# A change to a kernel

A Trainium2 kernel in Tile. Each change is traced through the code before it is run; then its result is given, and at the end why.

## The inputs

From the reference program:

~~~python
kernel_name = 'mk_adj_resnorm_d2_adj_512_b98d68'
def setup_inputs(seed: int = 0):
    np.random.seed(seed)
    _w = jnp.asarray
    def _rec_inputs():
        import jax
        import jax.numpy as jnp
        _gk = jax.random.key(seed)
        x = -0.0002928 + 1 * jax.random.normal(jax.random.fold_in(_gk, 1), (32, 512, 512), jnp.float32)
        _a = jax.random.bernoulli(jax.random.fold_in(_gk, 2), 0.0625, (512, 512))
        _a = jnp.logical_or(_a, jnp.swapaxes(_a, -1, -2))
        _a = jnp.logical_or(_a, jnp.eye(512, dtype=bool))
        _af = _a.astype(jnp.float32)
        adj = _af
        return x, adj
    x, adj = _rec_inputs()
    def _L0_gnn_setup():
        import jax, jax.numpy as jnp
        import numpy as np
        B, N, D = (4, 2048, 512)
        H, HD = (8, 64)
        key = jax.random.key(seed)
        ks = jax.random.split(key, 6)
        x = jax.random.normal(ks[0], (B, N, D), dtype=jnp.float32)
        adj = (jax.random.uniform(ks[1], (N, N)) < 0.1).astype(jnp.float32)
        adj = jnp.maximum(adj, jnp.eye(N, dtype=jnp.float32))
        s = 0.02
        Wq = jax.random.normal(ks[2], (D, H * HD), dtype=jnp.float32) * s
        Wk = jax.random.normal(ks[3], (D, H * HD), dtype=jnp.float32) * s
        Wv = jax.random.normal(ks[4], (D, H * HD), dtype=jnp.float32) * s
        bq = jnp.zeros((H * HD,), dtype=jnp.float32)
        bk = jnp.zeros((H * HD,), dtype=jnp.float32)
        bv = jnp.zeros((H * HD,), dtype=jnp.float32)
        return {'x': x, 'adj': adj, 'Wq': Wq, 'bq': bq, 'Wk': Wk, 'bk': bk, 'Wv': Wv, 'bv': bv}
    _L0_gnn_all = _L0_gnn_setup()
    _L0_gnn_in = {k: v for k, v in _L0_gnn_all.items() if k in ('Wq', 'bq', 'Wk', 'bk', 'Wv', 'bv', )}
    del _L0_gnn_all
    def _L1_gnn_setup():
        import jax, jax.numpy as jnp
        import numpy as np
        B, N, D, O = (8, 4096, 512, 512)
        key = jax.random.key(seed)
        k1, k2, k3, k4 = jax.random.split(key, 4)
        x = jax.random.normal(k1, (B, N, D), dtype=jnp.float32)
        adj = jax.random.uniform(k2, (N, N), dtype=jnp.float32)
        weight = jax.random.normal(k3, (D, O), dtype=jnp.float32) * 0.02
        bias = jax.random.normal(k4, (O,), dtype=jnp.float32) * 0.02
        return {'x': x, 'adj': adj, 'weight': weight, 'bias': bias}
    _L1_gnn_all = _L1_gnn_setup()
    _L1_gnn_in = {k: v for k, v in _L1_gnn_all.items() if k in ('weight', 'bias', )}
    del _L1_gnn_all
    return {
        "x": x,
        "adj": adj,
        "L0_gnn_Wq": _L0_gnn_in["Wq"],
        "L0_gnn_bq": _L0_gnn_in["bq"],
        "L0_gnn_Wk": _L0_gnn_in["Wk"],
        "L0_gnn_bk": _L0_gnn_in["bk"],
        "L0_gnn_Wv": _L0_gnn_in["Wv"],
        "L0_gnn_bv": _L0_gnn_in["bv"],
        "L1_gnn_weight": _L1_gnn_in["weight"],
        "L1_gnn_bias": _L1_gnn_in["bias"],
    }
~~~

## The kernel

This version passes the check below.

~~~python
from contextlib import ExitStack
import concourse.bass as bass
import concourse.tile as tile
from concourse import mybir
from concourse.masks import make_identity
from concourse._compat import with_exitstack
FP = mybir.dt.float32
FR = mybir.dt.float32r
I32 = mybir.dt.int32
U8 = mybir.dt.uint8
AF = mybir.ActivationFunctionType
ALU = mybir.AluOpType
AX = mybir.AxisListType
EPS = 1e-5
NEG = -1.0e9
P = 128
HD = 64
FACTORS = {1: ("A11", "B11"), 2: ("A12", "B21"), 3: ("S4", "B22"), 4: ("A22", "T4"),
           5: ("S1", "T1"), 6: ("S2", "T2"), 7: ("S3", "T3")}
ORDER = (1, 5, 6, 7, 2, 3, 4)
A_AT = {"A11": 0, "A12": 1, "A21": 2, "S3": 2, "A22": 3, "S1": 4, "S2": 5, "S4": 6}
B_AT = {"B11": 0, "B21": 1, "B12": 2, "T3": 2, "B22": 3, "T1": 4, "T2": 5, "T4": 6}
SQ = 32
XIN = 4
GROUP = 4
BOUND = 1.0e20
def load_row(nc, pool, v, name):
    t = pool.tile([P, v.shape[0]], FP, name=name)
    nc.sync.dma_start(t, bass.AP(tensor=v.tensor, offset=v.offset, ap=[[0, P], [1, v.shape[0]]]))
    return t
def load_col(nc, pool, v, name):
    t = pool.tile([P, v.shape[0] // P], FP, name=name)
    nc.sync.dma_start(t, v.rearrange("(c p) -> p c", p=P))
    return t
def load_weight(pool, w, name, queue):
    t = pool.tile([P, w.shape[0] // P, w.shape[1]], FP, name=name)
    queue.dma_start(t, w.rearrange("(c p) f -> p c f", p=P))
    return t
@with_exitstack
def general_kernel(ctx: ExitStack, tc, x, adj, Wq, bq, Wk, bk, Wv, bv, W1, b1, out):
    nc = tc.nc
    B, N, D = x.shape
    H = Wq.shape[1] // HD
    NB, DB = N // P, D // P
    root = float(HD) ** 0.5
    consts = ctx.enter_context(tc.tile_pool(name="g_consts", bufs=1))
    work = ctx.enter_context(tc.tile_pool(name="g_work", bufs=1))
    psum = ctx.enter_context(tc.tile_pool(name="g_psum", bufs=1, space=bass.MemoryType.PSUM))
    ident = consts.tile([P, P], FP, name="g_ident")
    make_identity(nc, ident)
    eps = consts.tile([P, 1], FP, name="g_eps")
    nc.gpsimd.memset(eps, EPS)
    wq = load_weight(consts, Wq, "g_wq", nc.scalar)
    wk = load_weight(consts, Wk, "g_wk", nc.sync)
    wv = load_weight(consts, Wv, "g_wv", nc.scalar)
    w1 = load_weight(consts, W1, "g_w1", nc.scalar)
    bq_c = load_col(nc, consts, bq, "g_bq")
    bk_c = load_col(nc, consts, bk, "g_bk")
    bv_r = load_row(nc, consts, bv, "g_bv")
    b1_r = load_row(nc, consts, b1, "g_b1")
    adj_s = consts.tile([P, NB, N], FP, name="g_adj")
    nc.sync.dma_start(adj_s, adj.rearrange("(c p) m -> p c m", p=P))
    mask = consts.tile([P, NB, N], FP, name="g_mask")
    nc.vector.tensor_scalar(mask, adj_s, 0.0, NEG * root, op0=ALU.is_equal, op1=ALU.mult)
    def transpose(dst, src):
        for c in range(NB):
            pt = psum.tile([P, NB, P], FP, name="g_pt")
            for m in range(NB):
                nc.tensor.transpose(pt[:, m, :], src[:, c, m * P:(m + 1) * P], ident)
            nc.vector.tensor_copy(dst[:, :, c * P:(c + 1) * P], pt)
    def product(dst, left, right, bias=None, col=None):
        for r in range(NB):
            pm = psum.tile([P, N], FP, name="g_pm")
            for d in range(DB):
                nc.tensor.matmul(pm, left[:, d, r * P:(r + 1) * P], right[:, d, :],
                                 start=(d == 0), stop=(d == DB - 1))
            if bias is not None:
                nc.vector.tensor_add(dst[:, r, :], pm, bias)
            elif col is not None:
                nc.vector.tensor_scalar(dst[:, r, :], pm, col[:, r:r + 1], None, op0=ALU.add)
            else:
                nc.vector.tensor_copy(dst[:, r, :], pm)
    def norm(rows):
        stat = work.tile([P, NB, 2], FP, name="g_stat")
        for c in range(NB):
            st = work.tile([P, nc.vector.BN_STATS_DIM], FP, name="g_bnst")
            nc.vector.bn_stats(st, rows[:, c, :])
            nc.vector.bn_aggr(stat[:, c, :], st)
        rstd = work.tile([P, NB], FP, name="g_rstd")
        nc.scalar.activation(rstd, stat[:, :, 1], AF.Sqrt, bias=eps)
        nc.vector.reciprocal(rstd, rstd)
        for c in range(NB):
            nc.vector.tensor_scalar(rows[:, c, :], rows[:, c, :], stat[:, c, 0:1], rstd[:, c:c + 1],
                                    op0=ALU.subtract, op1=ALU.mult)
    adjT = consts.tile([P, NB, N], FP, name="g_adjT")
    transpose(adjT, adj_s)
    with tc.For_i(0, B, 1) as b:
        rows = work.tile([P, NB, D], FP, name="g_x")
        nc.sync.dma_start(rows, x[bass.ds(b, 1)].rearrange("o (c p) d -> p (o c) d", p=P))
        flip = work.tile([P, NB, N], FP, name="g_flip")
        transpose(flip, rows)
        q = work.tile([P, NB, N], FP, name="g_q")
        k = work.tile([P, NB, N], FP, name="g_k")
        v = work.tile([P, NB, D], FP, name="g_v")
        product(q, wq, flip, col=bq_c)
        product(k, wk, flip, col=bk_c)
        product(v, flip, wv, bias=bv_r)
        for c in range(NB):
            for h in range(H):
                lanes, hp = slice((h % 2) * HD, (h % 2 + 1) * HD), h // 2
                ps = psum.tile([P, N], FP, name="g_ps")
                nc.tensor.matmul(ps, q[lanes, hp, c * P:(c + 1) * P], k[lanes, hp, :], start=True, stop=True)
                neg = work.tile([P, N], FP, name="g_neg")
                nmax = work.tile([P, 1], FP, name="g_nmax")
                total = work.tile([P, 1], FP, name="g_sum")
                nc.vector.tensor_tensor_reduce(neg, ps, mask[:, c, :], scale=-1.0 / root, scalar=3.0e38,
                                               op0=ALU.add, op1=ALU.min, accum_out=nmax)
                e = work.tile([P, 1, N], FP, name="g_e")
                nc.scalar.activation(e[:, 0, :], neg, AF.Exp, bias=nmax, scale=-1.0, accum_out=total)
                pt = psum.tile([P, NB, P], FP, name="g_pt")
                for j in range(NB):
                    nc.tensor.transpose(pt[:, j, :], e[:, 0, j * P:(j + 1) * P], ident)
                et = work.tile([P, NB, P], FP, name="g_et")
                nc.vector.tensor_copy(et, pt)
                po = psum.tile([P, HD], FP, name="g_po")
                for j in range(NB):
                    nc.tensor.matmul(po, et[:, j, :], v[:, j, h * HD:(h + 1) * HD],
                                     start=(j == 0), stop=(j == NB - 1))
                nc.vector.reciprocal(total, total)
                att = work.tile([P, HD], FP, name="g_att")
                nc.vector.tensor_scalar(att, po, total, None, op0=ALU.mult)
                row = rows[:, c, h * HD:(h + 1) * HD]
                nc.vector.tensor_add(row, row, att)
        norm(rows)
        y = work.tile([P, NB, N], FP, name="g_flip")
        product(y, rows, adjT)
        for c in range(NB):
            nc.vector.tensor_add(rows[:, c, :], rows[:, c, :], b1_r)
        z = work.tile([P, NB, D], FP, name="g_v")
        product(z, y, w1)
        nc.vector.tensor_add(rows, rows, z)
        norm(rows)
        nc.sync.dma_start(out[bass.ds(b, 1)].rearrange("o (c p) d -> p (o c) d", p=P), rows)
def gnn_resnorm_kernel(tc, *args):
    nc = tc.nc
    with tc.tile_pool(name="verdict", bufs=1) as keep:
        verdict = keep.tile([1, 1], I32, name="verdict")
        fast_kernel(tc, verdict, *args)
        amiss = nc.values_load(verdict[0:1, 0:1], min_val=0, max_val=1,
                               skip_runtime_bounds_check_because="it is a comparison's result, 0 or 1")
        with tc.If(amiss > 0):
            general_kernel(tc, *args)
@with_exitstack
def fast_kernel(ctx: ExitStack, tc, verdict, x, adj, Wq, bq, Wk, bk, Wv, bv, W1, b1, out):
    nc = tc.nc
    B, N, D = x.shape
    H = Wq.shape[1] // HD
    HP = H // 2
    NB = N // P
    DB = D // P
    assert N == 512 and D == 512 and H * HD == D
    root = float(HD) ** 0.5
    consts = ctx.enter_context(tc.tile_pool(name="consts", bufs=1))
    work = ctx.enter_context(tc.tile_pool(name="work", bufs=2))
    psum = ctx.enter_context(tc.tile_pool(name="psum", bufs=1, space=bass.MemoryType.PSUM))
    ctx.enter_context(tc.manual_schedule())
    def bank(*shape):
        return psum.tile([P, *shape], FP, name="bank", tag="bank", bufs=8)
    X, IN = {}, {}
    half = N // 2
    def load(b):
        X[b] = work.tile([P, NB, D], FP, name="xT" if b == B - 1 > 1 else "xs", bufs=1 if b == B - 1 > 1 else 2)
        nc.sync.dma_start(X[b], x[b].rearrange("(c p) d -> p c d", p=P))
    def load_blocks(b):
        for c in range(NB):
            IN[b, c] = work.tile([P, D], FP, name="xin", bufs=XIN)
            nc.sync.dma_start(IN[b, c], x[b, c * P:(c + 1) * P, :])
    def load_squares(b):
        for d in range(DB):
            IN[b, d] = work.tile([P, N // SQ, SQ], FP, name="xin", bufs=XIN)
            for i in range(P // SQ):
                cols = x[b, :, d * P + i * SQ:d * P + (i + 1) * SQ]
                nc.sync.dma_start(IN[b, d][i * SQ:(i + 1) * SQ, :, :], cols.rearrange("(j r) f -> r j f", r=SQ))
    def load_factors(w, name):
        t = consts.tile([P, 7, 2, half], FP, name=name)
        for s in range(2):
            nc.sync.dma_start(t[:, 2 * s:2 * s + 2, :, :].rearrange("p a c f -> p (a c) f"),
                              w[:, s * half:(s + 1) * half].rearrange("(c p) f -> p c f", p=P))
        return t
    load_blocks(0)
    wq = load_factors(Wq, "wq")
    bq_c = load_col(nc, consts, bq, "bq_c")
    wk = load_factors(Wk, "wk")
    bk_c = load_col(nc, consts, bk, "bk_c")
    adj_s = work.tile([P, NB, N], FP, name="yT", bufs=1)
    nc.sync.dma_start(adj_s, adj.rearrange("(c p) m -> p c m", p=P))
    wv = load_factors(Wv, "wv")
    bv_r = load_row(nc, consts, bv, "bv_r")
    if B > 1:
        load_squares(1)
    load(0)
    w1 = load_factors(W1, "w1")
    b1_r = load_row(nc, consts, b1, "b1_r")
    if B > 1:
        load(1)
    ident = consts.tile([P, P], FP, name="ident")
    make_identity(nc, ident)
    ones = consts.tile([P, 1], FP, name="ones")
    nc.gpsimd.memset(ones, 1.0)
    fold = consts.tile([P, SQ], FP, name="fold")
    nc.gpsimd.tensor_add(fold, ident[:, 0:SQ], ident[:, SQ:2 * SQ])
    for i in (2, 3):
        nc.gpsimd.tensor_add(fold, fold, ident[:, i * SQ:(i + 1) * SQ])
    eps = consts.tile([P, 1], FP, name="eps")
    nc.gpsimd.memset(eps, EPS)
    sums = consts.tile([P, NB, GROUP], FP, name="sums")
    inverses = consts.tile([P, NB, GROUP], FP, name="inverses")
    nc.gpsimd.memset(sums, 0.0)
    nc.gpsimd.memset(inverses, 0.0)
    adjT = consts.tile([P, NB, N], FR, name="adjT")
    inexact = consts.tile([P, NB], FP, name="inexact")
    gap = consts.tile([P, NB, N], U8, name="gap")
    def adjacency(c):
        pt = bank(NB, P)
        for m in range(NB):
            nc.tensor.transpose(pt[:, m, :], adj_s[:, c, m * P:(m + 1) * P], ident)
        nc.scalar.activation(adjT[:, :, c * P:(c + 1) * P], pt, AF.Copy)
        nc.vector.tensor_scalar(gap[:, :, c * P:(c + 1) * P], pt, 0.0, None, op0=ALU.is_equal)
    def look_for_low_half(c):
        kept = work.tile([P, N], FR, name="high")
        nc.scalar.activation(kept, adj_s[:, c, :], AF.Copy)
        cut = work.tile([P, N], FP, name="attT")
        nc.vector.tensor_tensor(cut, adj_s[:, c, :], kept.bitcast(FP), op=ALU.not_equal)
        nc.vector.tensor_reduce(inexact[:, c:c + 1], cut, axis=AX.X, op=ALU.add)
    XT, QT, KT, V = {}, {}, {}, {}
    def sum_weights(w, n):
        b11, b21, b12, b22, t1, t2, t4 = (w[:, i, :, :] for i in range(7))
        nc.vector.tensor_sub(*((t1, b12, b11), (b12, b22, b12), (t2, b22, t1), (t4, b21, t2))[n])
    def combine(w, bias):
        for n in range(4):
            sum_weights(w, n)
        width = bias.shape[1] // 2
        nc.vector.tensor_sub(bias[:, width:], bias[:, width:], bias[:, :width])
    def combine_rows(t):
        a11, a12, a21, _, s1, s2, s4 = (t[:, i, :, :] for i in range(7))
        nc.gpsimd.tensor_sub(s2, s1, a11)
        nc.gpsimd.tensor_sub(a21, a11, a21)
        nc.gpsimd.tensor_sub(s4, a12, s2)
    def x_transpose(b, c):
        if c == 0:
            XT[b] = work.tile([P, 7, 2, half], FP, name="xT", bufs=1)
        xt = XT[b]
        pt = bank(2, 2, P)
        for d in range(DB):
            nc.tensor.transpose(pt[:, d // 2, d % 2, :], IN[b, c][:, d * P:(d + 1) * P], ident)
        below, cols = c // 2, slice(c % 2 * P, (c % 2 + 1) * P)
        nc.scalar.activation(xt[:, 2 * below:2 * below + 2, :, cols], pt, AF.Copy)
        if below:
            nc.vector.tensor_add(xt[:, A_AT["S1"], :, cols], pt[:, 1, :, :], xt[:, A_AT["A21"], :, cols])
    def turn_squares(b, d):
        if d == 0:
            XT[b] = work.tile([P, 7, 2, half], FP, name="xT", bufs=1)
        xt = XT[b]
        nc.vector.transpose(xt[:, d // 2:d // 2 + 3:2, d % 2, :],
                            IN[b, d].rearrange("p j f -> p (j f)").rearrange("p (a n) -> p a n", a=2))
    def sum_rows(b):
        xt = XT[b]
        if b:
            nc.gpsimd.tensor_add(xt[:, A_AT["S1"], :, :], xt[:, A_AT["A21"], :, :], xt[:, A_AT["A22"], :, :])
        combine_rows(xt)
    def block_product(pm, t, w, i, turned=False):
        left, right = FACTORS[i]
        left, right = t[:, A_AT[left], :, :], w[:, B_AT[right], :, :]
        if turned:
            left, right = right, left
        for r in range(2):
            for d in range(2):
                nc.tensor.matmul(pm[:, r, :], left[:, d, r * P:(r + 1) * P], right[:, d, :],
                                 start=(d == 0), stop=(d == 1))
    def project(b, which, i):
        w, bias, store = {"q": (wq, bq_c, QT), "k": (wk, bk_c, KT), "v": (wv, bv_r, V)}[which]
        values = which == "v"
        if i == 1:
            store[b] = [work.tile([P, NB, half] if values else [P, 2, N], FP, name=which, bufs=3 if values else 2) for _ in range(2)]
        if values:
            c11, c12 = (t[:, 0:2, :] for t in store[b])
            c21, c22 = (t[:, 2:4, :] for t in store[b])
        else:
            c11, c12 = (t[:, :, 0:half] for t in store[b])
            c21, c22 = (t[:, :, half:] for t in store[b])
        pm = bank(2, half)
        block_product(pm, XT[b], w, i, turned=not values)
        add = nc.vector.tensor_add
        if i in (1, 5):
            out_, s = (c11, 0) if i == 1 else (c22, 1)
            if values:
                add(out_, pm, bias[:, None, s * half:(s + 1) * half].to_broadcast([P, 2, half]))
            else:
                for r in range(2):
                    nc.scalar.activation(out_[:, r, :], pm[:, r, :], AF.Identity,
                                         bias=bias[:, 2 * s + r:2 * s + r + 1])
        elif i == 6:
            add(c12, pm, c11)
        elif i == 7:
            add(c21, pm, c12)
            nc.gpsimd.tensor_add(c12, c12, c22)
            nc.gpsimd.tensor_add(c22, c22, c21)
        else:
            into = {2: c11, 3: c12, 4: c21}[i]
            add(into, pm, into)
    def flips(b):
        return [(turn_squares if b else x_transpose, b, c) for c in range(NB)] + [(sum_rows, b)] if b < B else []
    def projections(b):
        if b >= B:
            return []
        units = [(project, b, which, i) for which in "qkv" for i in ORDER]
        for n in (5, 12):
            units[n:n + 4] = units[n + 2:n + 4] + units[n:n + 2]
        return units
    STAT, RSTD, SHIFT, HIGH, LOW = {}, {}, {}, {}, {}
    def statistics(b, which, c):
        if b + which not in STAT:
            STAT[b + which] = work.tile([P, 2 * NB, 2], FP, name="stat", bufs=3)
            RSTD[b + which] = work.tile([P, 2 * NB], FP, name="rstd", bufs=3)
            SHIFT[b + which] = work.tile([P, 2 * NB], FP, name="shift", bufs=3)
        st = work.tile([P, nc.vector.BN_STATS_DIM], FP, name="bnst")
        nc.vector.bn_stats(st, X[b][:, c, :])
        nc.vector.bn_aggr(STAT[b + which][:, which * NB + c, :], st)
    def square_root(t, slots):
        nc.scalar.activation(RSTD[t][:, slots], STAT[t][:, slots, 1], AF.Sqrt, bias=eps)
    def invert_root(t, slots):
        rstd = RSTD[t][:, slots]
        nc.vector.reciprocal(rstd, rstd)
        nc.vector.scalar_tensor_tensor(SHIFT[t][:, slots], STAT[t][:, slots, 0], -1.0, rstd,
                                       op0=ALU.mult, op1=ALU.mult)
    def normalise(t, slot):
        row = X[t - slot // NB][:, slot % NB, :]
        nc.scalar.activation(row, row, AF.Identity, bias=SHIFT[t][:, slot:slot + 1],
                             scale=RSTD[t][:, slot:slot + 1])
    def split_high(b, d):
        if b == B - 2 and d > 1:
            both = work.tile([P, 2, NB, P], FR, name="k", bufs=2)
            high, low = both[:, 0, :, :], both[:, 1, :, :]
        else:
            high = work.tile([P, NB, P], FR, name="high")
            low = work.tile([P, NB, P], FR, name="low")
        HIGH[b, d], LOW[b, d] = high, low
        nc.scalar.activation(high, X[b][:, :, d * P:(d + 1) * P], AF.Copy)
    def split_low(b, d):
        cols = X[b][:, :, d * P:(d + 1) * P]
        nc.vector.tensor_sub(LOW[b, d], cols, HIGH[b, d].bitcast(FP))
        nc.gpsimd.tensor_add(cols, cols, b1_r[:, None, d * P:(d + 1) * P].to_broadcast([P, NB, P]))
    def split(b, d):
        split_high(b, d)
        split_low(b, d)
    def store(b, blocks=None):
        for c in blocks or ():
            nc.sync.dma_start(out[b, c * P:(c + 1) * P, :], X[b][:, c, :])
        if blocks is None:
            nc.sync.dma_start(out[b].rearrange("(c p) d -> p c d", p=P), X[b])
    def turn_over(b):
        store(b - 2)
        load(b)
    YT, MIX = {}, {}
    def aggregate(b, d):
        if d == 0:
            YT[b] = work.tile([P, 7, 2, half], FP, name="yT", bufs=1)
        yt = YT[b]
        pm = bank(2, half)
        parts = [part[:, m, :] for part in (LOW.pop((b, d)), HIGH.pop((b, d))) for m in range(NB)]
        for n, part in enumerate(parts):
            nc.tensor.matmul(pm.rearrange("p a n -> p (a n)"), part, adjT[:, n % NB, :],
                             start=(n == 0), stop=(n == 2 * NB - 1))
        nc.scalar.activation(yt[:, d // 2:d // 2 + 3:2, d % 2, :], pm, AF.Copy)
        if d >= 2:
            nc.vector.tensor_add(yt[:, A_AT["S1"], d % 2, :], pm[:, 1, :], yt[:, A_AT["A21"], d % 2, :])
        if d == DB - 1:
            combine_rows(yt)
    def split_rows(b, c):
        high = HIGH[b, c] = work.tile([P, D], FR, name="high")
        low = LOW[b, c] = work.tile([P, D], FR, name="low")
        row = X[b][:, c, :]
        nc.scalar.activation(high, row, AF.Copy)
        nc.vector.tensor_sub(low, row, high.bitcast(FP))
    def add_bias(b, c):
        nc.vector.tensor_add(X[b][:, c, :], X[b][:, c, :], b1_r)
    def aggregate_rows(b):
        yt = YT[b] = work.tile([P, 7, 2, half], FP, name="yT", bufs=1)
        banks = [bank(2, half) for _ in range(DB)]
        for c in range(NB):
            for d, pm in enumerate(banks):
                for part in (LOW[b, c], HIGH[b, c]):
                    nc.tensor.matmul(pm.rearrange("p a n -> p (a n)"), part[:, d * P:(d + 1) * P], adjT[:, c, :],
                                     start=(c == 0 and part is LOW[b, c]), stop=(c == NB - 1 and part is HIGH[b, c]))
        for d, pm in enumerate(banks):
            block = yt[:, d // 2:d // 2 + 3:2, d % 2, :]
            if d % 2:
                nc.vector.tensor_copy(block, pm)
            else:
                nc.scalar.activation(block, pm, AF.Copy)
            if d >= 2:
                nc.vector.tensor_add(yt[:, A_AT["S1"], d % 2, :], pm[:, 1, :], yt[:, A_AT["A21"], d % 2, :])
        combine_rows(yt)
    def convolve(b, i):
        pm = bank(2, half)
        block_product(pm, YT[b], w1, i)
        x11, x12, x21, x22 = (X[b][:, 2 * r:2 * r + 2, s * half:(s + 1) * half] for r in range(2) for s in range(2))
        if i == 1:
            MIX[b] = work.tile([P, 2, half], FP, name="mix", tag="q" if b >= B - 3 else "low", bufs=2)
            nc.scalar.activation(MIX[b], pm, AF.Copy)
        if i in (6, 7):
            nc.vector.tensor_add(MIX[b], pm, MIX[b])
            for block in (x12,) if i == 6 else (x22, x21):
                nc.gpsimd.tensor_add(block, block, MIX[b])
        for block in {1: (x11,), 5: (x12, x22), 2: (x11,), 3: (x12,), 4: (x21,)}.get(i, ()):
            nc.vector.tensor_add(block, pm, block)
    def aggregation(b):
        return [[(f, b, d) for d in range(DB)] if b >= 0 else [] for f in (split, aggregate)]
    def convolution(b):
        return [(convolve, b, i) for i in (1, 2, 5, 6, 7, 3, 4)] if b >= 0 else []
    E, ES, AT, PART, INVERSE = {}, {}, {}, {}, {}
    PAIRS = GROUP // 2
    def scores(b, g):
        later = []
        for hp in range(g * PAIRS, (g + 1) * PAIRS):
            for j in range(NB):
                e = E[b, hp, j] = work.tile([P, 2, N], FP, name="e", bufs=8)
                ps = [bank(N) for _ in range(2)]
                for s in range(2):
                    lanes = slice(s * HD, (s + 1) * HD)
                    keys, queries = KT[b][hp // 2][lanes, hp % 2, :], QT[b][hp // 2][lanes, hp % 2, :]
                    nc.tensor.matmul(ps[s], keys[:, j * P:(j + 1) * P], queries, start=True, stop=True)
                for s in range(2):
                    nc.vector.scalar_tensor_tensor(e[:, s, :], gap[:, j, :], NEG * root, ps[s],
                                                   op0=ALU.mult, op1=ALU.add)
                nc.scalar.activation(e, e, AF.Exp, scale=1.0 / root)
            added = [(add_exponentials, b, hp, j) for j in range(1, NB)]
            if hp % PAIRS:
                later = added
            else:
                run(added)
        return later
    def add_exponentials(b, hp, j):
        if j == 1:
            ES[b, hp] = work.tile([P, 2, N], FP, name="es", bufs=PAIRS)
        nc.gpsimd.tensor_add(ES[b, hp], ES[b, hp] if j > 1 else E[b, hp, 0], E[b, hp, j])
    def attend(b, hp):
        po = bank(N)
        for j in range(NB):
            e = E.pop((b, hp, j))
            for s in range(2):
                h = 2 * (hp % 2) + s
                values = V[b][hp // 2][:, j, h * HD:(h + 1) * HD]
                nc.tensor.matmul(po[s * HD:(s + 1) * HD, :], values, e[:, s, :],
                                 start=(j == 0), stop=(j == NB - 1))
        AT[b, hp] = work.tile([P, N], FP, name="attT")
        nc.scalar.activation(AT[b, hp], po, AF.Copy)
    def fold_squares(b, hp):
        if hp % PAIRS == 0:
            PART[b, hp // PAIRS] = work.tile([P, GROUP, N // SQ], FP, name="part")
        es = ES.pop((b, hp))
        for s in range(2):
            square = work.tile([P, N // SQ, SQ], FP, name="square", bufs=1)
            nc.vector.transpose(square.rearrange("p j f -> p (j f)"), es[:, s, :])
            nc.vector.tensor_reduce(PART[b, hp // PAIRS][:, 2 * (hp % PAIRS) + s, :], square, axis=AX.X, op=ALU.add)
    def add_up(b, g):
        part = PART.pop((b, g)).rearrange("p h (j i) -> p i j h", i=P // SQ)
        pm = bank(NB, GROUP)
        for i in range(P // SQ):
            nc.tensor.matmul(pm[i * SQ:(i + 1) * SQ, :, :], fold, part[:, i, :, :], start=True, stop=True,
                             tile_position=(0, i * SQ))
        inverse = INVERSE[b, g] = work.tile([P, NB, GROUP], FP, name="inverse")
        nc.vector.reciprocal(inverse, pm)
        nc.vector.tensor_add(sums, pm, sums)
        nc.gpsimd.tensor_add(inverses, inverses, inverse)
    def residual(b, hp):
        at = AT.pop((b, hp))
        pt = bank(NB, 2, HD)
        for c in range(NB):
            nc.tensor.transpose(pt[:, c, :, :], at[:, c * P:(c + 1) * P], ident)
        first = 2 * hp % GROUP
        inverse = INVERSE[b, 2 * hp // GROUP][:, :, first:first + 2]
        nc.vector.tensor_mul(pt, pt, inverse[:, :, :, None].to_broadcast([P, NB, 2, HD]))
        cols = X[b][:, :, hp * P:(hp + 1) * P]
        nc.vector.tensor_add(cols, pt.rearrange("p c s d -> p c (s d)"), cols)
        if hp == HP - 1 and b < B - 1:
            for c in range(NB):
                statistics(b, 0, c)
    def judge():
        seen = consts.tile([P, 3], FP, name="seen")
        nc.vector.tensor_reduce(seen[:, 0:1], sums, axis=AX.XY, op=ALU.add)
        nc.vector.tensor_reduce(seen[:, 1:2], inverses, axis=AX.XY, op=ALU.add)
        nc.vector.tensor_reduce(seen[:, 2:3], inexact, axis=AX.X, op=ALU.add)
        well = consts.tile([P, 3], FP, name="well")
        nc.vector.tensor_scalar(well[:, 0:2], seen[:, 0:2], BOUND, None, op0=ALU.is_le)
        nc.vector.tensor_scalar(well[:, 2:3], seen[:, 2:3], 0.0, None, op0=ALU.is_equal)
        nc.vector.tensor_mul(well[:, 0:1], well[:, 0:1], well[:, 1:2])
        nc.vector.tensor_mul(well[:, 0:1], well[:, 0:1], well[:, 2:3])
        return well[:, 0:1]
    def run(units):
        for unit in units:
            unit[0](*unit[1:])
    run(flips(0))
    combine(wq, bq_c)
    first = projections(0)
    run(first[:5])
    combine(wk, bk_c)
    run(first[5:9])
    combine(wv, bv_r)
    for c in range(NB):
        adjacency(c)
        run(first[9 + c:10 + c])
    run(first[13:16])
    later = scores(0, 0)
    run(first[16:18] + later + first[18:])
    def norm(t, which):
        if t - which < 0:
            return []
        lo, hi = which * NB, (which + 1) * NB
        return [(square_root, t, slice(lo, hi)), (invert_root, t, slice(lo, hi))] + [
            (normalise, t, slot) for slot in range(lo, hi)]
    def folds(b, g):
        return [(fold_squares, b, hp) for hp in range(g * PAIRS, (g + 1) * PAIRS)]
    def survey(b):
        return [(statistics, b, 1, c) for c in range(NB)] if b >= 0 else []
    def weighed(units):
        weight = {project: 0.5, aggregate: 0.55, x_transpose: 0.13, convolve: 0.5}
        return [(u, weight.get(u[0], 0.0)) for u in units]
    def units_of(b):
        made, turned = projections(b + 1), flips(b + 2)
        splits, gathered = aggregation(b - 1)
        young, old, seen = norm(b - 1, 0) if b < B - 1 else [], norm(b - 1, 1), survey(b - 2)
        ready = [(turn_over, b)] if 1 < b < B - 1 else []
        if b == B - 1:
            older = convolution(b - 2)
            lows = [(split_low, b - 1, d) for d in range(DB - 1)]
            units = weighed(lows[:2] + older[:3] + lows[2:] + splits[3:] + older[3:5] + folds(b, 1)[:1] + older[5:] + gathered[:2]
                            + folds(b, 1)[1:] + gathered[2:] + seen)
            return units, [sum(w for _, w in units)] * 2
        if old:
            both = [[(f, b - 1, slice(0, 2 * NB))] for f in (square_root, invert_root)]
            behind = [seen[:2], seen[2:]] + both + [old[2:4], old[4:] + ready] + [[u] for u in young[2:]]
        else:
            behind = [ready] + [[u] for u in young]
        if b == 0:
            behind = [[]] + [[(sum_weights, w1, n)] for n in range(4)] + [[(look_for_low_half, c)] for c in range(NB)]
        behind += [[] for _ in range(11 - len(behind))] + [splits[:1], [], splits[1:2]]
        behind += [[] for _ in range(16 - len(behind))]
        units = []
        for k, unit in enumerate(made[:16]):
            units += [unit] + behind[k]
        first = sum(w for _, w in weighed(units))
        values = made[16:]
        units += values[:3] + gathered[:1] + splits[2:3] + gathered[1:2] + values[3:] + splits[3:]
        if b == B - 2 > 0:
            units += [(load, B - 1)]
        units += gathered[2:3] + turned[:1] + gathered[3:]
        convolved = convolution(b - 1) if b < B - 2 else []
        for k in range(7):
            units += convolved[k:k + 1] + (turned[k + 1:k + 2] if k < 3 else turned[4:] if k == 4 else [])
        units = weighed(units)
        return units, [first, sum(w for _, w in units)]
    GROUPS = H // GROUP
    groups = [(b, g) for b in range(B) for g in range(GROUPS)]
    for i, (b, g) in enumerate(groups):
        if g == 0:
            units, ends = units_of(b)
            done = 0.0
        def release():
            run(later)
            later.clear()
        def work_until(part):
            nonlocal done
            begin = ends[g - 1] if g else 0.0
            while units and (units[0][1] == 0 or done < begin + (ends[g] - begin) * part - 0.3):
                unit, w = units.pop(0)
                if unit[0] == fold_squares and unit[2] % PAIRS:
                    release()
                run([unit])
                done += w
                if unit[0] == (project if b < B - 1 else convolve):
                    if b == B - 1 or unit[3] == 7:
                        release()
        for hp in range(g * PAIRS, (g + 1) * PAIRS):
            attend(b, hp)
        if i == len(groups) - 1:
            add_up(b, g)
            break
        first_folds = folds(b, g)
        run(first_folds[:1] + flips(1) if i == 0 else first_folds)
        later = scores(*groups[i + 1])
        if i == 0:
            run(first_folds[1:])
            work_until(0.2)
        add_up(b, g)
        if g == 0 and b + 2 < B:
            load_squares(b + 2)
        work_until((0.6 if b != B - 2 else 1.0) if g else 0.85)
        for hp in range(g * PAIRS, (g + 1) * PAIRS):
            residual(b, hp)
        work_until(1.0)
        if g == GROUPS - 1:
            run([u for u, _ in units])
            if b == B - 2:
                run(norm(b, 0) + [(split_high, b, d) for d in range(DB - 1)])
        release()
    t = B - 1
    rest, last = convolution(t - 1), convolution(t)
    for hp in range(HP - PAIRS, HP):
        residual(t, hp)
    run(rest[:1])
    old, seen = norm(t - 1, 1), survey(t - 1)
    run(old[:1] + rest[1:2] + old[1:])
    if t > 1:
        store(t - 2)
    for c in range(NB):
        statistics(t, 0, c)
    ahead = norm(t, 0)
    run(ahead[:1] + rest[2:3] + ahead[1:2])
    for c in range(NB):
        run(ahead[2 + c:3 + c] + rest[3 + c:4 + c])
        split_rows(t, c)
    run(rest[3 + NB:])
    for c in range(NB):
        add_bias(t, c)
    run(seen[:2])
    aggregate_rows(t)
    halves = {}
    def half_statistics(c, s):
        if c not in halves:
            halves[c] = work.tile([P, 2, nc.vector.BN_STATS_DIM], FP, name="halves", bufs=NB)
        nc.vector.bn_stats(halves[c][:, s, :], X[t][:, c, s * half:(s + 1) * half])
    old = norm(t, 1)
    beside = {1: seen[2:], 2: old[:2], 5: old[2:3], 6: old[3:5], 7: old[5:]}
    for unit in last:
        run([unit] + beside.get(unit[2], []))
        if unit[2] == 2:
            well = judge()
        if unit[2] == 7 and t > 0:
            store(t - 1)
        for c, s in {2: ((0, 0), (1, 0)), 3: ((2, 1), (3, 1), (0, 1), (1, 1)), 4: ((2, 0), (3, 0))}.get(unit[2], ()):
            half_statistics(c, s)
            if (c < 2) == (s == 1):
                if t + 1 not in STAT:
                    for table, name, shape in ((STAT, "stat", (2 * NB, 2)), (RSTD, "rstd", (2 * NB,)),
                                               (SHIFT, "shift", (2 * NB,))):
                        table[t + 1] = work.tile([P, *shape], FP, name=name, bufs=3)
                nc.vector.bn_aggr(STAT[t + 1][:, NB + c, :], halves[c])
        ready = {3: (0, 1), 4: (2, 3)}.get(unit[2], ())
        if ready:
            slots = slice(NB + ready[0], NB + ready[1] + 1)
            square_root(t + 1, slots)
            invert_root(t + 1, slots)
            for c in ready:
                normalise(t + 1, NB + c)
                store(t, [c])
    pm = bank(N)
    nc.tensor.matmul(pm[0:1, 0:1], well, ones[:, 0:1], start=True, stop=True)
    nc.vector.tensor_scalar(verdict, pm[0:1, 0:1], P - 0.5, None, op0=ALU.is_lt)
_INS = ["x", "adj", "L0_gnn_Wq", "L0_gnn_bq", "L0_gnn_Wk", "L0_gnn_bk", "L0_gnn_Wv", "L0_gnn_bv",
        "L1_gnn_weight", "L1_gnn_bias"]
def kernel(**inputs):
    import numpy as np
    import concourse.bacc as bacc
    from concourse.bass_utils import run_bass_kernel_spmd
    nc = bacc.Bacc("TRN2", target_bir_lowering=False, num_devices=1)
    arrays, args = {}, []
    for name in _INS:
        a = np.ascontiguousarray(inputs[name])
        arrays[f"in_{name}_dram"] = a
        args.append(nc.dram_tensor(f"in_{name}_dram", a.shape, mybir.dt.from_np(a.dtype), kind="ExternalInput").ap())
    shape = arrays["in_x_dram"].shape
    args.append(nc.dram_tensor("out_dram", shape, FP, kind="ExternalOutput").ap())
    with tile.TileContext(nc) as tc:
        gnn_resnorm_kernel(tc, *args)
    r = run_bass_kernel_spmd(nc, [arrays], core_ids=[0])
    return r.results[0]["out_dram"]
~~~

## The check

Each version is built for the chip and then run in the instruction-level simulator with its race detector on. The run must end, and the outputs must be finite and agree with the reference within bounds. A version can fail by a data race, a semaphore race, a deadlock, NaN or inf, wrong values, a read of memory that it has not written, or a refusal by the build. The simulator fills memory that was never written with NaN and refuses most reads of bytes that still belong to an earlier tile. Tile gives a tile its slot at its first write; tiles of one tag take their slots in the order in which the code first writes them, while other ready work may be reordered; a deadlock over slots is found when the kernel is built.

## Change 1, to the kernel above

~~~diff
--- before.py
+++ after.py
@@ -418,7 +418,7 @@
         return [[(f, b, d) for d in range(DB)] if b >= 0 else [] for f in (split, aggregate)]
     def convolution(b):
         return [(convolve, b, i) for i in (1, 2, 5, 6, 7, 3, 4)] if b >= 0 else []
-    E, ES, AT, PART, INVERSE = {}, {}, {}, {}, {}
+    E, ES, AT, SQUARES, PART, INVERSE = {}, {}, {}, {}, {}, {}
     PAIRS = GROUP // 2
     def scores(b, g):
         later = []
@@ -453,16 +453,17 @@
                 values = V[b][hp // 2][:, j, h * HD:(h + 1) * HD]
                 nc.tensor.matmul(po[s * HD:(s + 1) * HD, :], values, e[:, s, :],
                                  start=(j == 0), stop=(j == NB - 1))
+        SQUARES[b, hp] = work.tile([P, 2, N], FP, name="e", bufs=8)
         AT[b, hp] = work.tile([P, N], FP, name="attT")
         nc.scalar.activation(AT[b, hp], po, AF.Copy)
     def fold_squares(b, hp):
         if hp % PAIRS == 0:
-            PART[b, hp // PAIRS] = work.tile([P, GROUP, N // SQ], FP, name="part")
-        es = ES.pop((b, hp))
-        for s in range(2):
-            square = work.tile([P, N // SQ, SQ], FP, name="square", bufs=1)
-            nc.vector.transpose(square.rearrange("p j f -> p (j f)"), es[:, s, :])
-            nc.vector.tensor_reduce(PART[b, hp // PAIRS][:, 2 * (hp % PAIRS) + s, :], square, axis=AX.X, op=ALU.add)
+            PART[b, hp // PAIRS] = work.tile([P, GROUP, N // SQ], FP, name="part", bufs=1)
+        square = SQUARES.pop((b, hp))
+        nc.vector.transpose(square.rearrange("p s n -> p (s n)"), ES.pop((b, hp)).rearrange("p s n -> p (s n)"))
+        heads = slice(2 * (hp % PAIRS), 2 * (hp % PAIRS) + 2)
+        nc.vector.tensor_reduce(PART[b, hp // PAIRS][:, heads, :], square.rearrange("p s (j f) -> p s j f", f=SQ),
+                                axis=AX.X, op=ALU.add)
     def add_up(b, g):
         part = PART.pop((b, g)).rearrange("p h (j i) -> p i j h", i=P // SQ)
         pm = bank(NB, GROUP)
@@ -534,8 +535,7 @@
         if b == B - 1:
             older = convolution(b - 2)
             lows = [(split_low, b - 1, d) for d in range(DB - 1)]
-            units = weighed(lows[:2] + older[:3] + lows[2:] + splits[3:] + older[3:5] + folds(b, 1)[:1] + older[5:] + gathered[:2]
-                            + folds(b, 1)[1:] + gathered[2:] + seen)
+            units = weighed(lows[:2] + older[:3] + lows[2:] + splits[3:] + older[3:5] + older[5:] + gathered + seen)
             return units, [sum(w for _, w in units)] * 2
         if old:
             both = [[(f, b - 1, slice(0, 2 * NB))] for f in (square_root, invert_root)]
@@ -574,8 +574,6 @@
             begin = ends[g - 1] if g else 0.0
             while units and (units[0][1] == 0 or done < begin + (ends[g] - begin) * part - 0.3):
                 unit, w = units.pop(0)
-                if unit[0] == fold_squares and unit[2] % PAIRS:
-                    release()
                 run([unit])
                 done += w
                 if unit[0] == (project if b < B - 1 else convolve):
@@ -583,14 +581,15 @@
                         release()
         for hp in range(g * PAIRS, (g + 1) * PAIRS):
             attend(b, hp)
+        folded = folds(b, g)
         if i == len(groups) - 1:
+            run(folded)
             add_up(b, g)
             break
-        first_folds = folds(b, g)
-        run(first_folds[:1] + flips(1) if i == 0 else first_folds)
+        run(folded[:1] + flips(1) if i == 0 else folded)
         later = scores(*groups[i + 1])
         if i == 0:
-            run(first_folds[1:])
+            run(folded[1:])
             work_until(0.2)
         add_up(b, g)
         if g == 0 and b + 2 < B:
@@ -626,9 +625,10 @@
     run(seen[:2])
     aggregate_rows(t)
     halves = {}
+    spare = work.tile([P, NB, 2, nc.vector.BN_STATS_DIM], FP, name="part", bufs=1)
     def half_statistics(c, s):
         if c not in halves:
-            halves[c] = work.tile([P, 2, nc.vector.BN_STATS_DIM], FP, name="halves", bufs=NB)
+            halves[c] = spare[:, c, :, :]
         nc.vector.bn_stats(halves[c][:, s, :], X[t][:, c, s * half:(s + 1) * half])
     old = norm(t, 1)
     beside = {1: seen[2:], 2: old[:2], 5: old[2:3], 6: old[3:5], 7: old[5:]}
~~~

### Trace

1. Hunks in order.
 - The dictionary line gains `SQUARES`.
 - `attend` creates `SQUARES[b, hp]`, a `[P, 2, N]` tile under tag `e` with `bufs=8`, the tag that `scores` uses.
 - `fold_squares` drops tag `square`. One transpose covers 1024 columns and one reduce covers two heads. Tag `part` goes from 2 buffers to 1.
 - `units_of` for `b == B - 1` loses both `folds(b, 1)` pieces.
 - `work_until` loses the `release()` before an odd fold.
 - The main loop names `folded`, runs it in the last group before `add_up`, and for `i == 0` still splits it around `scores`.
 - The tail takes `halves` from one `spare` tile under tag `part`.

2. Constants: H = 8 and `GROUP = 4`, so `GROUPS` is 2 and `PAIRS` is 2. Here B = 32 and NB = 4. One call of `scores` first-writes 2 × 4 = 8 tiles of tag `e`. That is every slot of the tag.

3. Is the wider transpose legal, and does it give the same blocks? Source and destination are both `[128, 1024]` fp32 in SBUF. The Trainium skill's Vector engine page says that the engine transposes independent 32×32 blocks. 1024 columns make 32 blocks, of which the first 16 are head s = 0 and the next 16 are s = 1. The reduce views the tile as `[P, 2, 16, 32]` and writes `[P, 2, 16]` into `PART[...][:, heads, :]`. For hp even, heads is 0:2; for hp odd, 2:4. The old code wrote index `2 * (hp % PAIRS) + s`, which gives the same places. This closes.

4. Is `ES[b, hp]` complete before its fold? For even hp, `scores` runs the adds itself. For odd hp they sit in `later`. The first group's are run by `run(first[16:18] + later + first[18:])`. Every later group's are run at the latest by the `release()` that ends the preceding loop trip. The last group's folds now run inside trip i = 63, after the `release()` of trip 62. Removing the release in `work_until` leaves no fold ahead of its adds.

5. `part` with one buffer: the order of first writes is (0,0), (0,1), and so on. `add_up(b, g)` reads a part on TensorE, and the next group's fold comes later in the code. The tail's `spare` comes after the last `add_up`. It holds 4 × 2 × `BN_STATS_DIM` floats and is written through `bn_stats` before each `bn_aggr` reads a `c`. The condition `(c < 2) == (s == 1)` fires on the second half written: for c = 0, 1 the order is s = 0 then 1; for c = 2, 3 it is 1 then 0. Every byte that is read is written.

6. Slots of tag `e` in an ordinary trip, for example i = 5 (b = 2, g = 1). Eight E tiles of that group are live. `attend` for both hp reads them. Folds for both hp then take two freed slots, and each square ends at its reduce. Then `scores(*groups[6])` writes eight tiles, the last of which reuse slots freed by E tiles or squares. All the readers that must finish stand earlier in the code. No cycle appears here.

7. The last trip, i = 63: `attend` twice, two folds into freed slots, `add_up`, break. No further E tile follows, so this trip is free of a cycle too.

8. The first trip, i = 0, has another order: `run(folded[:1] + flips(1) if i == 0 else folded)`, then `later = scores(*groups[i + 1])`, then `run(folded[1:])`. The first writes under tag `e`, by position, are:
 - 1 to 8: E(0,0,j) and E(0,1,j), j = 0..3.
 - 9: the square of hp 0.
 - 10 to 17: E(0,2,j) and E(0,3,j).
 - 18: the square of hp 1, the transpose in `folded[1:]`.
 The `tile()` call for that last square is earlier, in `attend`, but the slot comes at the first write, so it reserves nothing.

9. Can position 18 find a slot? Once position 17 is written, the eight tiles 10 to 17 fill all eight slots unless one of them has been released. The square of hp 0 had to give its slot up for position 17 to be placed. A tile among 10 to 17 is released only after its last reader. After the in-place exponential inside `scores`, the readers of E(0,2,j) and E(0,3,j) are `add_exponentials` on GpSimd and the value matmuls of `attend(0, 2)` and `attend(0, 3)`. Those attends are at the top of trip i = 1.

10. Could an attend of trip 1 run ahead of the waiting fold? Between them stands `add_up(0, 0)` on TensorE. It multiplies `fold` by `part[:, i, :, :]` with all four heads, so it needs the hp 1 reduce into `PART[0, 0]`, which reads the square at position 18. Its output `pm = bank(NB, GROUP)` has tag `bank`, and so has `po = bank(N)` in `attend(0, 2)`. Tiles of one tag are first written in code order, so `po` cannot be started before `pm`. The TensorE order of matmuls in this manually scheduled code says the same.

11. The ring is therefore: the square of hp 1 needs a slot of tag `e`; the slot needs `attend(0, 2)` or `attend(0, 3)`; their `po` follows the `pm` of `add_up(0, 0)`; that `pm` needs `PART[0, 0]` heads 2:4; and those need the square of hp 1. Could slots handed out at `tile()` save it? Then positions 9 and 10 would be the two squares, and the seventh and eighth E tiles of the next group would follow in their slots. The eighth would wait for the hp 1 square's reduce, which stands after it on VectorE. That reading closes a ring as well.

12. Why did the old order live? The old `square` had its own tag with one buffer, so the hp 1 fold after `scores` competed only with the earlier square, released at its own reduce. Moving it into tag `e` creates the dependence.

13. Weighing: the transpose, reduce, `part` and `spare` changes hold. The ring in trip 0 involves no timing and occurs on every schedule, before any value could be wrong. The forecast is a deadlock over the slots of tag `e`, found when the kernel is built.

Verdict before the run: it deadlocks (chance of passing: 4 in 100).

### Result

The version deadlocked.

~~~text
DeadlockException: Deadlock detected!
Tile e_452 (needed by I-535, InstStreamTranspose from kernel.py::463) is waiting for a slot of tag 'e' (without tag= or offset=, a tile's tag is its name) of pool 'work' (bufs=8); all of that tag's slots are held by e_467, e_475, e_483, e_491, e_503, e_511, e_519, e_527.
Tile xin_1004 (needed by I-1005, InstDMACopy from kernel.py::183) is waiting for a slot of tag 'xin' (without tag= or offset=, a tile's tag is its name) of pool 'work' (bufs=4); all of that tag's slots are held by xin_570, xin_575, xin_580, xin_585.
If the tiles on a line above must be live at the same time, raise bufs= for their tag or give some of them another tag.
  line 674, in kernel: with tile.TileContext(nc) as tc:
~~~

## Trying a fix

Steps 8 to 11 found it: `e_452`, needed by the transpose I-535 at line 463, is the hp 1 square, and `e_467` through `e_527` are the eight tiles of `scores(0, 1)`. The `xin_1004` line likely follows from that stall. The fold must precede `scores`.

~~~diff
--- before.py
+++ after.py
@@ -587,8 +587,7 @@
             add_up(b, g)
             break
-        run(folded[:1] + flips(1) if i == 0 else folded)
+        run(folded[:1] + flips(1) + folded[1:] if i == 0 else folded)
         later = scores(*groups[i + 1])
         if i == 0:
-            run(folded[1:])
             work_until(0.2)
         add_up(b, g)
~~~

Both squares of trip 0 now take slots freed by `attend(0, 0)` and `attend(0, 1)`, and end at reduces ahead of `scores(0, 1)`, as in every other trip. `ES[0, 1]` is complete before the loop, and `flips(1)` needs only finished projections and loads. The slot counts and the space stay unchanged. The remaining risk is a fault hidden by the deadlock, perhaps in the moved last folds or in `spare`; the trace found none there, so a pass is likely. Chance of passing: 88 in 100.

The patched version passed the check.

The pass confirms that taking both squares before the eight tiles breaks the ring, and the check finds no fault hidden behind it; the version was not run on a chip. The patch cures the fault for the check and keeps the whole change. It gives up the hp 1 fold standing behind `scores` in the first trip. "The fold must precede `scores`" is too strong: a tag of its own for the square also lets it follow, as before the change.

## Why change 1 failed

The deciding rule stands under "The check": a tile gets its slot at its first write, and tiles of one tag are first written in code order. The `work.tile` call in `attend` therefore reserves nothing for the hp 1 square.

Before the change the same order in the first trip was safe, because `square` had its own tag with one buffer and competed only with the earlier square.

On a chip. The build stops while the instructions are being ordered, so no program exists and nothing reaches a chip.

The trace in hindsight. Steps 8 to 11 decided it, and they hold: they place the square of hp 1 behind eight tiles whose release depends on it. The second half of step 11 tests a slot rule that "The check" excludes, and the outcome does not rest on it. The deadlock left steps 3 to 5 untested, but the patched version, which keeps the wide transpose, the single `part` buffer and `spare`, passed. The xin wait was not foreseen and is likely secondary.

To carry over. When a scratch tile moves into a tag whose slots one call can fill, check in every trip, the special first one included, whether its first write comes after that call, and whether the release of those slots depends on the scratch tile's own result.
